# A change to a kernel

A Trainium2 kernel in raw Bass. Each change is traced through the code before it is run; then its result is given, and at the end why.

## The inputs

From the reference program:

~~~python
kernel_name = 'mk_xattn_ffn_d2_seqx_r4_e6f02d'
~~~

The reference program's inputs, by name, type and shape:

~~~text
x: float32 [64, 128, 512]
ctx_2048: float32 [64, 128, 512]
L0_ffn_w_up: float32 [1024, 512]
L0_ffn_w_down: float32 [512, 1024]
L1_ffn_workspace: float32 [16, 512]
L1_ffn_compete_w: float32 [16, 512]
L1_ffn_compete_b: float32 [16]
L1_ffn_write_w: float32 [512, 512]
L1_ffn_write_b: float32 [512]
L1_ffn_in_proj_w: float32 [1536, 512]
L1_ffn_in_proj_b: float32 [1536]
L1_ffn_out_proj_w: float32 [512, 512]
L1_ffn_out_proj_b: float32 [512]
L1_ffn_ig_w: float32 [1, 512]
L1_ffn_ig_b: float32 [1]
L1_ffn_norm_pre_w: float32 [512]
L1_ffn_norm_post_w: float32 [512]
~~~

## The kernel

This version passes the check below. Parts that the changes do not touch are left out, as marked.

~~~python
from contextlib import ExitStack
import concourse.bass as bass
from concourse import mybir
F32 = mybir.dt.float32
BF16 = mybir.dt.bfloat16
ALU = mybir.AluOpType
ACT = mybir.ActivationFunctionType
AX = mybir.AxisListType
def at_least(eng, sem, count):
    if isinstance(count, int) and count <= 0:
        return
    assert isinstance(count, int) or count.min_val >= 1
    eng.wait_ge(sem, count)
class Held:
    def __init__(self, eng, passed):
        self.eng, self.passed = eng, passed
    def wait_ge(self, sem, count):
        self.eng.wait_ge(sem, count)
        if not isinstance(count, int):
            self.eng.sem_inc(self.passed, 1)
class Semaphores:
    def __init__(self, nc, prefix, stack):
        self.nc, self.prefix, self.handles = nc, prefix, []
        stack.callback(self.clear)
    def __call__(self, name):
        self.handles.append(self.nc.alloc_semaphore(self.prefix + name))
        return self.handles[-1]
    def clear(self):
        self.nc.clear_and_free_semaphores(self.handles)
        self.nc.all_engine_barrier()
class Step:
    GROUPS, SLOTS = 128, 3
    def __init__(self, turn, k):
        self.turn, self.k = turn, k
    def exists(self, ahead):
        return not isinstance(self.turn, int) or 0 <= self.k + ahead < self.GROUPS
    def group(self, ahead):
        return self.turn * 6 + (self.k + ahead)
    def batch(self, ahead):
        return self.turn * 3 + (self.k + ahead) // 2
    def half(self, ahead):
        return (self.k + ahead) % 2
    def slot(self, ahead):
        return (self.k + ahead) // 2 % self.SLOTS
    def lap(self, ahead):
# ... lines 46 to 59 stand in the diff
    def __init__(self, nc, st, w_upT, w_downT, heads_out, recips, hadamard):
        def sb(name, shape, dt):
            return st.enter_context(nc.sbuf_tensor("w_" + name, shape, dt))
        sem = Semaphores(nc, "w_", st)
        KU, KD = w_upT.shape[0] // 128, w_downT.shape[0] // 128
        NU, ND = w_upT.shape[1], w_downT.shape[1]
        assert KU * NU == KD * ND
        self.N = KU * NU
        self.up_rows = w_upT.rearrange("(k p) n -> p k n", p=128)
        self.down_rows = w_downT.rearrange("(k p) n -> p k n", p=128)
        self.C1, self.RI = float(KU * 128) ** -0.5, float(KD * 128) ** -0.5
        self.rows = heads_out.rearrange("(b g) (j r) m -> b (g j) r m", g=2, r=32)
        self.recips, self.hadamard = recips, hadamard
        self.up, self.down = sb("up_ternary", [128, KU, NU], BF16), sb("down_ternary", [128, KD, ND], BF16)
        self.coef = sb("coef", [128, 2], F32)
        self.identf, self.identb = sb("identf", [128, 128], F32), sb("identb", [128, 128], BF16)
        self.had = sb("had", [128, 384], F32)
        self.sums, self.recip = sb("sums", [128, 4, 32], F32), sb("recip", [128, 4, 32], F32)
        self.rows_in = [[sb(f"{n}{i}", [128, 512], F32) for i in range(3)] for n in ("first_in", "second_in", "third_in")]
        self.sums_loaded, self.recips_stored = ([sem(f"{n}{i}") for i in range(4)] for n in ("sums_loaded", "recips_stored"))
        self.x_loaded, self.o_loaded, self.r_loaded = ([sem(f"{n}{i}") for i in range(4)] for n in ("x_loaded", "o_loaded", "r_loaded"))
        self.recip_done = sem("recip_done")
    def recip_rows(self, b):
        return self.recips[b].rearrange("(h o p) m -> h o (p m)", h=8, o=1).to_broadcast([8, 16, 512])
def attention0(nc, x, ctx, ctxT, ident, heads_out, ffn):
    B, C, M = x.shape
    D = 16
    H = C // D
    G = 4
    GROUPS = B * H // G
    NT = M // 128
    KROW = 6 * D
    KALL = KROW + 2
    EPS = 1e-5
    NB = Step.SLOTS
    SCALE = float(D) ** -0.5
    assert GROUPS == Step.GROUPS
    with ExitStack() as st:
        def sb(name, shape, dt):
# ... lines 99 to 165 left out
            elif s.exists(-back):
                pe.wait_ge(exp_done, s.group(-back) * SCORES + (before if before < TURN else before - 1) + 1)
        @block.sync
        def _(sp):
            held = Held(sp, sp_passed)
            def load_weights(j):
                c = j % 4
                src = ffn.up_rows[:, c:c + 1, :] if j % 8 < 4 else ffn.down_rows[:, 2 * c:2 * c + 2, :]
                sp.dma_start(w_in[:, c, :].rearrange("p (k n) -> p k n", k=src.shape[1]), src).then_inc(w_loaded[c], 16)
            def step(s):
                if 119 <= s.k:
                    sp.wait_ge(w_sums_done, s.k - 118)
                    load_weights(s.k - 115)
                if s.k == 117:
                    for j in range(4):
                        load_weights(j)
                    for p in range(2):
                        sp.wait_ge(out_stored[p], 16 * 4)
                    for b in range(4):
                        sp.dma_start(ffn.sums[:, b, :], ffn.rows[b, :, 16, :].rearrange("h (p m) -> h p m", m=32)).then_inc(ffn.sums_loaded[b], 16)
                if s.half(8) == 0 and s.exists(8):
                    b, i = s.batch(8), s.slot(8)
                    at_least(held, q_split_done, b - (NB - 1))
                    at_least(held, k_split_done, b - (NB - 1))
                    at_least(held, v_done, b - (NB - 1))
                    sp.dma_start(x_in[i][:, :], by_channel(x[b])).then_inc(x_loaded[i], 16)
                    sp.dma_start(c_in[i][:, :], by_channel(ctx[b])).then_inc(c_loaded[i], 16)
                    sp.dma_start(cT_in[i][:, :].rearrange("p (t c) -> p t c", t=NT), ctxT[b].rearrange("(t p) c -> p t c", p=128)).then_inc(cT_loaded[i], 16)
                if s.k == -7:
                    sp.dma_start(identf[:, :], ident).then_inc(ident_loaded, 16)
                    sp.dma_start(had[:, 0:128], ffn.hadamard).then_inc(ident_loaded, 16)
                if s.half(4) == 0 and s.exists(4):
                    b, i = s.batch(4), s.slot(4)
                    if s.k != -4:
                        held.wait_ge(q_split_done, b + 1)
                    held.wait_ge(k_split_done, b + 1)
                    at_least(held, scores_filled, (b - (NB - 1)) * (2 * SCORES))
                    if s.k != -4:
                        for n, part in enumerate((0, 0, 1, 1, 0, 2)):
# ... lines 205 to 211 stand in the diff
            sp.wait_ge(q_split_done, B)
            sp.wait_ge(k_split_done, B)
            sp.wait_ge(v_done, B)
            for b in range(FIRST):
                sp.dma_start(ffn.rows_in[0][b][:, :], x[b]).then_inc(ffn.x_loaded[b], 16)
                sp.dma_start(ffn.rows_in[1][b][:, :], ffn.rows[b, :, 0:16, :]).then_inc(ffn.o_loaded[b], 16)
                sp.wait_ge(ffn.recips_stored[b], 16)
                sp.dma_start(ffn.rows_in[2][b][:, :], ffn.recip_rows(b)).then_inc(ffn.r_loaded[b], 16)
            for j in range(12, 16):
                sp.wait_ge(w_ternary_done, j - 11)
                load_weights(j)
            for i in range(2):
                sp.wait_ge(out_stored[i], 16 * GROUPS // 2)
        @block.gpsimd
        def _(pool):
            pool.memset(neg_half[:, :], -0.5).then_inc(preset, 1)
            pool.wait_ge(preset, 1)
            pool.memset(V[0][:, :, :, D:2 * D], 1.0).then_inc(preset, 1)
            pool.wait_ge(preset, 2)
            held = Held(pool, pool_passed)
            LINKS = 9
            def step(s):
                if s.half(6) == 0 and s.exists(6):
                    b, i = s.batch(6), s.slot(6)
                    def link(n, ins):
                        ins.then_inc(pool_chain, 1)
                        held.wait_ge(pool_chain, b * LINKS + n)
                    held.wait_ge(moments_done, b + 1)
                    link(1, pool.tensor_scalar(var_eps[:, :], mean_var[:, i, 1:2], 1.0, EPS, ALU.mult, ALU.add))
                    if s.k == -4:
                        pool.wait_ge(q_split_done, 1)
                    link(2, pool.tensor_tensor(rstd[:, :], var_eps[:, :], neg_half[:, :], ALU.pow))
                    if s.k == -6:
                        pool.sem_inc(pool_chain, 4)
                if s.half(6) == 0 and s.exists(6) and s.k != -6:
                    b, i = s.batch(6), s.slot(6)
                    link(3, pool.tensor_scalar(z[:, :], x_in[i][:, :], mean_var[:, i, 0:1], rstd[:, :], ALU.subtract, ALU.mult))
                    at_least(held, Q_loaded[i], s.lap(6) * 96)
                    q = q_split[:, i]
                    link(4, pool.tensor_scalar(q[:, 0, :], z[:, :], 1.0, 0.0, ALU.mult, ALU.add))
                    link(5, pool.tensor_tensor(rest[:, 0, :], z[:, :], q[:, 0, :], ALU.subtract))
                    link(6, pool.tensor_scalar(q[:, 1, :], rest[:, 0, :], 1.0, 0.0, ALU.mult, ALU.add))
                    pool.tensor_tensor(q[:, 2, :], rest[:, 0, :], q[:, 1, :], ALU.subtract).then_inc(q_split_done, 1)
                    held.wait_ge(q_split_done, b + 1)
                if s.half(5) == 0 and s.exists(5):
                    b, i = s.batch(5), s.slot(5)
                    def link(n, ins):
                        ins.then_inc(pool_chain, 1)
                        held.wait_ge(pool_chain, b * LINKS + n)
                    held.wait_ge(c_loaded[i], s.lap(5) * 16 + 16)
                    at_least(held, K_loaded[i], s.lap(5) * 96)
                    k = k_split[:, i]
                    link(7, pool.tensor_scalar(k[:, 0, :], c_in[i][:, :], 1.0, 0.0, ALU.mult, ALU.add))
                    link(8, pool.tensor_tensor(rest[:, 1, :], c_in[i][:, :], k[:, 0, :], ALU.subtract))
                    link(9, pool.tensor_scalar(k[:, 1, :], rest[:, 1, :], 1.0, 0.0, ALU.mult, ALU.add))
                    pool.tensor_tensor(k[:, 2, :], rest[:, 1, :], k[:, 1, :], ALU.subtract).then_inc(k_split_done, 1)
                    held.wait_ge(k_split_done, b + 1)
                if s.k == -3:
                    for i in range(1, NB):
                        pool.memset(K[i][KROW:KALL, :, :], 1.0).then_inc(preset, 1)
                        pool.wait_ge(preset, 1 + 2 * i)
                        pool.memset(V[i][:, :, :, D:2 * D], 1.0).then_inc(preset, 1)
                        pool.wait_ge(preset, 2 + 2 * i)
                if s.half(3) == 0 and s.exists(3):
                    b, i = s.batch(3), s.slot(3)
                    held.wait_ge(cT_loaded[i], s.lap(3) * 16 + 16)
# ... lines 278 to 284 stand in the diff
            pool.tensor_tensor(w_root[:, :], w_scale[:, 1:2], w_half[:, :], ALU.pow).then_inc(w_root_done, 1)
        @block.vector
        def _(dve):
            held = Held(dve, dve_passed)
            def step(s):
                if s.exists(2):
                    g, p = s.group(2), s.half(2)
                    for u in range(2 * G):
                        dve.wait_ge(max_filled, g * (2 * G) + (u + 1))
                        dve.tensor_reduce(neg_max[:, p, 2 * u:2 * u + 2], max_ps[u % 2][:, :, :], AX.X, ALU.max,
                                          negate=True).then_inc(max_taken, 1)
                    dve.wait_ge(max_taken, g * (2 * G) + 2 * G)
                    at_least(dve, max_turned, g - 1)
                    dve.tensor_copy(max_parts[:, p, 0:G * NT], neg_max[:, p, :]).then_inc(max_hi_done, 1)
                    dve.wait_ge(max_hi_done, g + 1)
                    dve.tensor_tensor(max_parts[:, p, G * NT:2 * G * NT], neg_max[:, p, :], max_parts[:, p, 0:G * NT],
                                      ALU.subtract).then_inc(max_parts_done, 1)
                    dve.wait_ge(max_parts_done, g + 1)
                if s.half(7) == 0 and s.exists(7):
                    b, i = s.batch(7), s.slot(7)
                    dve.wait_ge(x_loaded[i], s.lap(7) * 16 + 16)
                    dve.bn_stats(stats[:, :], x_in[i][:, :]).then_inc(stats_done, 1)
                    at_least(dve, q_split_done, b - (NB - 1))
                    held.wait_ge(stats_done, b + 1)
                    dve.bn_aggr(mean_var[:, i, :], stats[:, :]).then_inc(moments_done, 1)
                    dve.wait_ge(moments_done, b + 1)
                if s.k == -7:
                    q = q_split[:, 0]
                    dve.wait_ge(pool_chain, 2)
                    dve.tensor_scalar(z[:, :], x_in[0][:, :], mean_var[:, 0, 0:1], rstd[:, :], ALU.subtract, ALU.mult).then_inc(first_chain, 1)
                    dve.wait_ge(first_chain, 1)
                    dve.tensor_copy(q[:, 0, :], z[:, :]).then_inc(first_chain, 1)
                    dve.wait_ge(first_chain, 2)
                    dve.tensor_tensor(rest[:, 0, :], z[:, :], q[:, 0, :], ALU.subtract).then_inc(first_chain, 1)
                    dve.wait_ge(first_chain, 3)
                    dve.tensor_copy(q[:, 1, :], rest[:, 0, :]).then_inc(first_chain, 1)
                    dve.wait_ge(first_chain, 4)
                    dve.tensor_tensor(q[:, 2, :], rest[:, 0, :], q[:, 1, :], ALU.subtract).then_inc(q_split_done, 1)
                if s.k == -5:
                    dve.memset(K[0][KROW:KALL, :, :], 1.0).then_inc(first_ones, 1)
                    dve.wait_ge(ident_loaded, 32)
                    dve.tensor_copy(identb[:, :], identf[:, :]).then_inc(ident_ready, 1)
                    dve.tensor_copy(had[:, 128:256], had[:, 0:128]).then_inc(ident_ready, 1)
                    dve.tensor_scalar(had[:, 256:384], had[:, 0:128], -1.0, None, ALU.mult).then_inc(ident_ready, 1)
                    dve.memset(w_ones[:, :], 1.0).then_inc(ident_ready, 1)
                if 118 <= s.k:
                    j = s.k - 118
                    dve.wait_ge(w_loaded[j % 4], j // 4 * 16 + 16)
                    dve.tensor_reduce(w_sums[:, j // 4, j % 4:j % 4 + 1], w_in[:, j % 4, :], AX.X, ALU.add,
                                      apply_absolute_value=True).then_inc(w_sums_done, 1)
                if 119 <= s.k < 119 + FIRST:
# ... lines 336 to 342 stand in the diff
            dve.tensor_scalar(w_scale[:, :], w_total[:, :], 1.0 / (128 * ffn.N), 1e-5, ALU.mult, ALU.max).then_inc(w_scale_done, 1)
            dve.wait_ge(w_scale_done, 1)
            dve.reciprocal(w_inv[:, :], w_scale[:, :]).then_inc(w_inv_done, 1)
            dve.wait_ge(w_inv_done, 1)
            for j in range(8):
                i, c = j // 4, j % 4
                dst = ffn.up[:, c, :] if i == 0 else ffn.down[:, 2 * c:2 * c + 2, :].rearrange("p k n -> p (k n)")
                dve.wait_ge(w_loaded[c], i * 16 + 48)
                dve.tensor_scalar(w_in[:, c, :], w_in[:, c, :], w_inv[:, i:i + 1], ROUND, ALU.mult, ALU.add).then_inc(w_rounded, 1)
                dve.wait_ge(w_rounded, j + 1)
                dve.tensor_scalar(w_in[:, c, :], w_in[:, c, :], ROUND - 1.0, ROUND + 1.0, ALU.max, ALU.min).then_inc(w_clipped, 1)
                dve.wait_ge(w_clipped, j + 1)
                dve.tensor_scalar(dst, w_in[:, c, :], ROUND, None, ALU.subtract).then_inc(w_ternary_done, 1)
            dve.tensor_scalar(w_step[:, :], w_scale[:, :], ffn.C1 * ffn.RI ** 0.5, None, ALU.mult).then_inc(w_step_done, 1)
            dve.wait_ge(w_step_done, 1)
            dve.tensor_scalar(w_floor[:, :], w_step[:, 0:1], 127.0e5 ** 0.5, None, ALU.mult).then_inc(w_floor_done, 1)
            dve.wait_ge(w_floor_done, 1)
            dve.reciprocal(ffn.coef[:, 0:1], w_floor[:, :]).then_inc(w_coef_done, 1)
            dve.wait_ge(w_root_done, 1)
            dve.tensor_scalar(ffn.coef[:, 1:2], w_step[:, 0:1], w_root[:, :], 1.0, ALU.mult, ALU.mult).then_inc(w_coef_done, 1)
            dve.wait_ge(w_coef_done, 2)
            dve.wait_ge(w_ternary_done, 8)
        @block.tensor
        def _(pe):
            def step(s):
                for k in range(SCORES):
                    if s.exists(0):
                        g, i = s.group(0), s.slot(0)
                        if k == 0 and s.k == 0:
                            pe.wait_ge(preset, 2 * NB)
                            pe.wait_ge(first_ones, 1)
                        if k == 0:
                            pe.wait_ge(max_rows_in_Q[s.half(0)], s.pair(0) * 32 + 32)
                        wait_ring(pe, s, use_of(k))
                        h, n = s.half(0) * G + k // NT, k % NT * 128
                        pe.matmul(ring(s, use_of(k))[:, :], K[i][:, h, n:n + 128], Q[i][:, h, :],
                                  start=True, stop=True).then_inc(scores_filled, 1)
                    if s.exists(1) and k == TURN - 1:
                        g, p = s.group(1), s.half(1)
                        pe.wait_ge(max_parts_done, g + 1)
                        if s.k == -1:
                            pe.wait_ge(ident_ready, 4)
                        wait_ring(pe, s, TURN)
                        pe.transpose(turned(s), max_parts[:, p, :], identb[:, :]).then_inc(max_turned, 1)
                    if s.exists(2) and k % 2 == 1:
                        g, i, u = s.group(2), s.slot(2), k // 2
                        if u == 0 and s.half(2) == 0:
                            pe.wait_ge(Q_loaded[i], s.lap(2) * 96 + 96)
                            pe.wait_ge(K_loaded[i], s.lap(2) * 96 + 96)
                        at_least(pe, max_taken, g * (2 * G) + (u - 1))
                        h = s.half(2) * G + u // 2
                        for j in range(2):
                            m = (u % 2 * 2 + j) * 128
                            last = pe.matmul(max_ps[u % 2][:, j, :], Q[i][0:KROW, h, m:m + 128], K[i][0:KROW, h, :],
                                             start=True, stop=True)
                        last.then_inc(max_filled, 1)
                    if s.k == 126 and k == 6:
                        pe.wait_ge(w_sums_done, 8)
                        pe.wait_ge(max_taken, GROUPS * 2 * G)
                        pe.matmul(max_ps[0][:, 0, 0:8], w_ones[:, :], w_sums[:, :, :].rearrange("p i j -> p (i j)"),
                                  start=True, stop=True).then_inc(w_total_filled, 1)
                    if s.exists(-1) and k % NT == NT - 1:
                        g, i, p, t = s.group(-1), s.slot(-1), s.half(-1), k // NT
                        if t == 0:
                            pe.wait_ge(exp_done, g * SCORES + SCORES)
                            pe.wait_ge(v_done, s.batch(-1) + 1)
                            at_least(pe, out_copied, g)
                        for j in range(G):
# ... lines 411 to 417 stand in the diff
                for k in range(SCORES):
                    if s.exists(0):
                        g, p = s.group(0), s.half(0)
                        if k < NT:
                            at_least(act, pv_done, (g - 2) * NT + (k + 1))
                        act.wait_ge(scores_filled, g * SCORES + (k + 1))
                        act.activation(P[p][k // NT][:, k % NT, :], ring(s, use_of(k))[:, :], ACT.Exp, scale=SCALE).then_inc(exp_done, 1)
                    if s.exists(-2) and k == 1:
                        g, p = s.group(-2), s.half(-2)
                        act.wait_ge(pv_done, g * NT + NT)
                        at_least(act, out_stored[p], s.pair(-2) * 16)
                        act.activation(out_sb[:, p, :], pv_ps[:, :], ACT.Copy).then_inc(out_copied, 1)
                    if s.exists(-2) and k == 3:
                        g, p = s.group(-2), s.half(-2)
                        act.wait_ge(out_copied, g + 1)
                        act.dma_start(heads_out[g], out_sb[:, p, :]).then_inc(out_stored[p], 16)
                    if s.exists(1) and k == TURN - 1:
                        g, p = s.group(1), s.half(1)
                        act.wait_ge(max_turned, g + 1)
                        at_least(act, max_rows_in_Q[p], s.pair(1) * 32)
                        act.activation(max_rows[:, p, :], turned(s), ACT.Copy).then_inc(max_rows_done, 1)
                    if s.exists(1) and k == TURN:
                        g, p, i = s.group(1), s.half(1), s.slot(1)
                        act.wait_ge(max_rows_done, g + 1)
                        for t in range(2):
                            act.dma_start(Q[i][KROW + t:KROW + t + 1, p * G:(p + 1) * G, :],
                                          max_rows[t * G * NT:(t + 1) * G * NT, p, :]).then_inc(max_rows_in_Q[p], 16)
# ... lines 445 to 451 stand in the diff
    def exists(self, back):
        return not isinstance(self.turn, int) or 0 <= self.k - back < self.n
    def batch(self, back):
        return self.turn * 8 + (self.k - back)
    def slot(self, back, slots):
        return (self.k - back) % slots
# ... lines 458 to 471 stand in the diff
    CK = C // 128
    up, down, coef = ffn.up, ffn.down, ffn.coef
    I = up.shape[2]
    IK = I // 128
    C1 = float(C) ** -0.5
    EPS = 1e-5
    rows, recips = ffn.rows, ffn.recips
    identf, identb, had = ffn.identf, ffn.identb, ffn.had
    sums, recip = ffn.sums, ffn.recip
    sums_loaded, recips_stored, recip_done = ffn.sums_loaded, ffn.recips_stored, ffn.recip_done
    with ExitStack() as st:
        def sb(name, shape, dt):
            return st.enter_context(nc.sbuf_tensor("b_" + name, shape, dt))
        sem = Semaphores(nc, "b_", st)
        x_in, o_in, r_in = (first + [sb(n, [128, C], F32)] for first, n in zip(ffn.rows_in, ("x_in3", "o_in3", "r_in3")))
        scaled = sb("scaled", [128, C], F32)
        x1 = sb("x1", [128, 8, C], F32)
        stats, mean_var = sb("stats", [128, 6], F32), sb("mean_var", [128, 8, 2], F32)
        var_eps, rstd = sb("var_eps", [128, 8], F32), sb("rstd", [128, 8], F32)
        shift = sb("shift", [128, 8], F32)
        neg_half = sb("neg_half", [128, 1], F32)
        z, za, zb = sb("z", [128, 2, C], F32), sb("za", [128, C], F32), sb("zb", [128, 2, C], F32)
        zT = [sb(f"zT{i}", [128, CK, 128], F32) for i in range(2)]
        amax1, v1, mul1 = sb("amax1", [128, 8], F32), sb("v1", [128, 8], F32), sb("mul1", [128, 8], F32)
        ek, kd = sb("ek", [128, 8], F32), sb("kd", [128, 8], F32)
        amax2, v2, mul2, out_mul = sb("amax2", [128, 8], F32), sb("v2", [128, 8], F32), sb("mul2", [128, 8], F32), sb("out_mul", [128, 8], F32)
        rnd1, q1 = sb("rnd1", [128, C], F32), sb("q1", [128, 2, C], BF16)
        q1T = [sb(f"q1T{i}", [128, CK, 128], BF16) for i in range(2)]
        relu, sq = sb("relu", [128, I], F32), sb("sq", [128, 2, I // 2], F32)
        ua = sb("ua", [128, I], F32)
        u = [sb(f"u{i}", [128, IK, 128], F32) for i in range(2)]
        rnd2, q2 = sb("rnd2", [128, 2, I], F32), sb("q2", [128, 2, I], BF16)
        q2T = [sb(f"q2T{i}", [128, IK, 128], BF16) for i in range(2)]
        x2 = sb("x2", [128, 2, C], F32)
        def ps(name, shape, dt):
            return st.enter_context(nc.psum_tensor("b_" + name, shape, dt))
        zT_ps, t1_ps = ps("zT_ps", [128, CK, 128], F32), ps("t1_ps", [128, C], F32)
        qT_ps, hT_ps = ps("qT_ps", [128, IK, 128], BF16), ps("hT_ps", [128, IK, 128], F32)
        t2_ps, out_ps = ps("t2_ps", [128, I], F32), ps("out_ps", [128, C], F32)
# ... lines 511 to 523 left out
        def _(sp):
# ... lines 525 to 540 left out
            def step(t):
# ... lines 542 to 551 left out
            pipeline(sp, B, 7, step, lead=10, ahead=4)
# ... lines 553 to 555 left out
        def _(pool):
# ... lines 557 to 559 left out
            def step(t):
# ... lines 561 to 597 left out
            pipeline(pool, B, 3, step, lead=10)
        @block.vector
        def _(dve):
# ... lines 601 to 606 left out
            def step(t):
# ... lines 608 to 687 left out
            pipeline(dve, B, 7, step, lead=10, ahead=4)
        @block.tensor
        def _(pe):
            def step(t):
# ... lines 692 to 719 left out
                if t.exists(6):
                    b, i = t.batch(6), t.slot(6, 2)
                    pe.wait_ge(q2_done, b + 1)
                    pe.wait_ge(q1T_done, min(b + 4, B) if isinstance(b, int) else b + 4)
# ... lines 724 to 742 left out
            pipeline(pe, B, 8, step, lead=10)
        @block.scalar
        def _(act):
            def step(t):
# ... lines 747 to 802 left out
            pipeline(act, B, 5, step, lead=10)
# ... lines 804 to 851 left out
def causal_attention(nc, x, ctx, ctxT, ident, after, causal_cols, x_out, w):
# ... lines 853 to 858 left out
    with ExitStack() as st:
# ... lines 860 to 902 left out
        def _(sp):
# ... lines 904 to 908 left out
            def step(t):
# ... lines 910 to 938 left out
            pipeline(sp, B, 5, step, ahead=16)
# ... lines 940 to 942 left out
        def _(pool):
# ... lines 944 to 949 left out
            def step(t):
# ... lines 951 to 987 left out
            pipeline(pool, B, 5, step, ahead=8)
        @block.vector
        def _(dve):
# ... lines 991 to 995 left out
            def step(t):
# ... lines 997 to 1070 left out
            pipeline(dve, B, 5, step, ahead=8)
        @block.tensor
        def _(pe):
# ... lines 1074 to 1076 left out
            def step(t):
                for c in range(CK):
# ... lines 1079 to 1102 left out
                    if t.exists(3) and c == 0:
                        b = t.batch(3)
                        pe.wait_ge(v_loaded[t.slot(3, 4)], t.lap(3, 4) * 16 + 16)
                        pe.wait_ge(qT_done, min(b + 2, B) if isinstance(b, int) else b + 2)
# ... lines 1107 to 1125 left out
            pipeline(pe, B, 5, step)
        @block.scalar
        def _(act):
            act.wait_ge(const_in, 48)
            def step(t):
                for c in range(CK):
                    if t.exists(3) and c % 2 == 1:
                        b, i = t.batch(3), t.slot(3, 2)
                        act.wait_ge(pT_filled, b * CK + c + 1)
                        act.activation(PT[i][:, c * G:(c + 1) * G, :], pT_ps[1][:, :, :], ACT.Copy).then_inc(pT_odd_done, 1)
                    if t.exists(1) and c == 2:
                        b, i = t.batch(1), t.slot(1, 2)
                        act.wait_ge(qT_filled, b + 1)
                        at_least(act, s_filled, (b - 1) * CK)
                        act.activation(qT[i][:, :, :], bank_a[:, :, :], ACT.Copy).then_inc(qT_done, 1)
                    if t.exists(2):
                        b, i = t.batch(2), t.slot(2, 2)
                        act.wait_ge(bias_done, b * CK + c + 1)
                        if c == 0:
                            at_least(act, pT_filled, (b - 1) * CK)
                            at_least(act, total_done, b - 3)
                        for g in range(G):
                            h = c * G + g
                            act.activation(P[:, i, h, :], s_ps[:, c % 2, g // 2, g % 2 * 128:g % 2 * 128 + 128], ACT.Exp, scale=SCALE, bias=bias[:, i, h:h + 1],
                                           accum_out=sums[:, t.slot(2, 4), h:h + 1]).then_inc(exp_done, 1)
                        if c == CK - 1:
                            at_least(act, masked_v_done, b - 3)
                            act.activation(masked[:, t.slot(2, 4), :], bias[:, i, :], ACT.Exp, bias=cols[:, 1:2]).then_inc(masked_done, 1)
            pipeline(act, B, 5, step)
class Unit:
    UNITS = 16
    def __init__(self, q, k, back):
        self.q, self.k = q, k - back
    def exists(self):
        return not isinstance(self.q, int) or 0 <= self.k < self.UNITS
    def n(self):
        return self.q * 4 + self.k
    def pair(self):
        return self.k % 2
    def second(self):
        return self.k % 4 >= 2
    def turn(self):
        return self.q + self.k // 4
# ... lines 1169 to 1180 stand in the diff
    S, K, H = 16, 4, 8
    D = C // H
    CK = C // 128
    NB = 8
    EPS, NORM_EPS = 1e-6, 1e-5
    SCALE = float(D) ** -0.5
    FAR = 3.0e38
    with ExitStack() as st:
        def sb(name, shape, dt=F32):
            return st.enter_context(nc.sbuf_tensor("d_" + name, shape, dt))
        def ps(name, shape, dt=F32):
            return st.enter_context(nc.psum_tensor("d_" + name, shape, dt))
        sem = Semaphores(nc, "d_", st)
        identf, cw_in, cw, pre_col, cb_col, bias_cols = w.identf, w.cw_in, w.cw, w.pre_col, w.cb_col, w.bias_cols
        write_sb, wk_sb, wv_sb, wq_sb, wo_sb = w.weights
        write_b_row, post_row, out_b_parts, ones_rows, neg_half = w.write_b_row, w.post_row, w.out_b_parts, w.ones_rows, w.neg_half
        X, x_ms, x_r, z_part, z_square = w.X, w.x_ms, w.x_r, w.z_part, w.z_square
        stats, moments, var_eps, rstd = w.stats, w.moments, w.var_eps, w.rstd
        lg, chosen, WT, vd, ws_in, y = w.lg, w.chosen, w.WT, w.vd, w.ws_in, w.y
        bq_wide, ws_first, junk2 = w.bq_wide, w.ws_first, w.junk2
        XT = [sb(f"XT{i}", [128, CK, NB, 128]) for i in range(2)]
        junk, x_sq = sb("junk", [128, C], BF16), sb("x_sq", [128, NB])
        lt = sb("lt", [128, 256])
        lr = sb("lr", [128, NB, S])
        lg_out = sb("lg_out", [128, 136])
        top, neg_top = sb("top", [128, 8]), sb("neg_top", [128, 1])
        is_top, e_top, w_raw, w_top = sb("is_top", [128, 128]), sb("e_top", [128, 128]), sb("w_raw", [128, 128]), sb("w_top", [128, 128])
        w_sum, w_inv = sb("w_sum", [128, 1]), sb("w_inv", [128, 1])
        g = sb("g", [128, 2, C])
        gT = sb("gT", [128, CK, NB, S])
        ws_sum, ws_sq, ws_ms, ws_r = sb("ws_sum", [128, C]), sb("ws_sq", [128, 1]), sb("ws_ms", [128, 1]), sb("ws_r", [128, 1])
        ws = [sb(f"ws{i}", [128, C]) for i in range(2)]
        ws_base = [ws_in, sb("ws_base1", [128, C])]
        wsT = sb("wsT", [128, CK, 128])
        kd = sb("kd", [128, CK, NB, S])
        s_bias = sb("s_bias", [128, NB, CK, 2 * S])
        A = sb("A", [128, CK, NB, CK, 2 * S])
        sc = sb("sc", [128, 2, 512])
        sc_max, sc_exp = sb("sc_max", [128, 2, 32]), sb("sc_exp", [128, 2, 512])
# ... lines 1220 to 1241 left out
        (ws_sq_done, ws_ms_done, ws_r_done, ws_done, ws_base_done, wsT_filled, wsT_done, kv_filled, kd_done, vd_done, bias_filled,
         bias_done, a_filled, a_done) = map(
            sem, ("ws_sq_done", "ws_ms_done", "ws_r_done", "ws_done", "ws_base_done", "wsT_filled", "wsT_done", "kv_filled",
                  "kd_done", "vd_done", "bias_filled", "bias_done", "a_filled", "a_done"))
        (sc_filled, sc_done, sc_max_done, sc_sub_done, sc_exp_done, sc_sum_done, sc_inv_done, att_done, attT_filled, attT_done) = map(
            sem, ("sc_filled", "sc_done", "sc_max_done", "sc_sub_done", "sc_exp_done", "sc_sum_done", "sc_inv_done", "att_done",
                  "attT_filled", "attT_done"))
        (vo_filled, vo_done, xb_filled, y_done, y_sq_done, y_ms_done, y_r_done, final_done) = map(
            sem, ("vo_filled", "vo_done", "xb_filled", "y_done", "y_sq_done", "y_ms_done", "y_r_done", "final_done"))
        sp_passed, pool_passed, dve_passed = sem("sp_passed"), sem("pool_passed"), sem("dve_passed")
        block = st.enter_context(nc.Block())
        USES = ([(xT_done, NB, i) for i in range(NB)] + [(lt_done, 1, 0), (lr_done, 1, 0), (lg_done, 1, 0), (wT_done, 1, 0)]
                + [(g_done, 2, i) for i in range(2)] + [(gT_done, 2, i) for i in range(2)]
                + [(ws_sum_done, 1, 0), (wsT_done, 1, 0), (kd_done, 1, 0), (vd_done, 2, 1)]
                + [(a_done, 2 * CK, i) for i in (2, 3, 6, 7)])
        (U_XT, U_LT, U_L, U_LG, U_WT, U_G, U_GT, U_WR, U_WST, U_K, U_V, U_A) = (0, 8, 9, 10, 11, 12, 14, 16, 17, 18, 19, 20)
        assert len(USES) % 3 == 0
        def bank(pe, u, use):
            if use >= 3:
                s, per, i = USES[use - 3]
                at_least(pe, s, u.n() * per + (i + 1))
            else:
                s, per, i = USES[use - 3 + len(USES)]
                at_least(pe, s, (u.n() - 1) * per + (i + 1))
            return F[use % 3]
        @block.sync
        def _(sp):
            held = Held(sp, sp_passed)
            for i in range(4):
                sp.sem_inc(out_stored[i], 16)
            sp.sem_inc(out_ready, 2)
            def step(f, u, after):
                if u.exists() and u.second():
                    i = u.pair()
                    def load_first(b):
                        held.wait_ge(out_stored[b % 4], u.eight() * 32 + (b // 4 * 16 + 16))
                        sp.dma_start(x_first[:, b % 4, :], x[u.eight() * NB + b]).then_inc(x_first_loaded[b % 4], 16)
                    def store(b):
                        held.wait_ge(out_ready, u.eight() * NB + (b + 3))
                        sp.dma_start(x_out[u.eight() * NB + b], x_first[:, b % 4, :]).then_inc(out_stored[b % 4], 16)
                    for b in range(4):
                        load_first(b)
                    for b in range(NB):
                        if not isinstance(u.q, int):
                            held.wait_ge(y_done, u.n() * NB + (b + 1))
                            sp.dma_start(X[i][:, b, :], x[(u.eight() + 2) * NB + b]).then_inc(x_loaded[i][b // 4], 16)
                        if b >= 1:
                            store(b - 1)
                        if 3 <= b < NB - 1:
                            load_first(b + 1)
                    store(NB - 1)
            units(sp, step)
            for i in range(4):
                sp.wait_ge(out_stored[i], 16 + 16 * B // 4)
        @block.gpsimd
        def _(pool):
            held = Held(pool, pool_passed)
            def rms(sq, ms, r, ms_done, r_done, count, cols):
                pool.tensor_scalar(ms, sq, 1.0 / C, EPS, ALU.mult, ALU.add).then_inc(ms_done, 1)
                held.wait_ge(ms_done, count)
                pool.tensor_tensor(r, ms, neg_half[:, 0:cols], ALU.pow).then_inc(r_done, 1)
                held.wait_ge(r_done, count)
            def step(f, u, after):
                if f.exists() and not f.second() and f.k != 0:
                    e = f.eight()
                    held.wait_ge(moments_done, e * NB + NB)
                    pool.tensor_scalar(var_eps[:, :], moments[:, :, 1], 1.0, NORM_EPS, ALU.mult, ALU.add).then_inc(eps_done, 1)
                    held.wait_ge(eps_done, e + 1)
                    at_least(held, z_done, e * NB)
                    pool.tensor_tensor(rstd[:, :], var_eps[:, :], neg_half[:, :], ALU.pow).then_inc(rstd_done, 1)
                    held.wait_ge(rstd_done, e + 1)
                    n = f.n()
                    at_least(held, x_ms_done, n)
                    pool.tensor_tensor(z_part[:, :], moments[:, :, 1], rstd[:, :], ALU.mult).then_inc(z_part_done, 1)
                    held.wait_ge(z_part_done, e + 1)
                    pool.tensor_tensor(z_square[:, :], z_part[:, :], rstd[:, :], ALU.mult).then_inc(z_square_done, 1)
                    held.wait_ge(z_square_done, e + 1)
                    at_least(held, lr_done, n)
                    pool.tensor_scalar(x_ms[:, :], z_square[:, :], 1.0, EPS, ALU.mult, ALU.add).then_inc(x_ms_done, 1)
                    held.wait_ge(x_ms_done, n + 1)
                    pool.tensor_tensor(x_r[:, :], x_ms[:, :], neg_half[:, :], ALU.pow).then_inc(x_r_done, 1)
                    held.wait_ge(x_r_done, n + 1)
                if f.exists() and f.second():
                    n = f.n()
                    held.wait_ge(x_sq_done, f.eight() * NB + NB)
                    at_least(held, lr_done, n)
# ... lines 1328 to 1352 left out
            def add_first(u, b):
                m = u.eight() * NB + b
                held.wait_ge(final_done, u.n() * NB + (b + 1))
                held.wait_ge(x_first_loaded[b % 4], (u.eight() * 2 + (b // 4 + 1)) * 16)
# ... lines 1357 to 1366 left out
            units(pool, step)
        @block.vector
        def _(dve):
            held = Held(dve, dve_passed)
            LINKS = 6
            def moments_of(f, half):
                e = f.eight()
                dve.wait_ge(x_loaded[f.pair()][half], f.turn() * 64 + 64)
# ... lines 1375 to 1382 left out
            def step(f, u, after):
# ... lines 1384 to 1410 left out
                def final(b):
                    m = u.n() * NB + b
                    dve.wait_ge(y_r_done, m + 1)
                    if u.second():
                        dve.wait_ge(out_ready, u.eight() * NB + (b + 1))
# ... lines 1416 to 1419 left out
                def normalise(batches):
                    dve.wait_ge(rstd_done, f.eight() + 1)
# ... lines 1422 to 1424 left out
                first = f.exists() and not f.second() and f.k != 0
                if first:
# ... lines 1427 to 1429 left out
                if first:
# ... lines 1431 to 1527 left out
            units(dve, step)
        @block.tensor
        def _(pe):
            pe.wait_ge(const_ready, 10)
            def step(f, u, after):
# ... lines 1533 to 1570 left out
                if f.exists():
# ... lines 1572 to 1574 left out
                    for b in range(NB):
                        if not f.second():
                            pe.wait_ge(z_done, f.eight() * NB + (b + 1))
# ... lines 1578 to 1637 left out
                if f.exists():
                    if isinstance(n, int) and n == 0:
# ... lines 1640 to 1682 left out
            units(pe, step)
        @block.scalar
        def _(act):
            act.wait_ge(small_in, 16 * (7 + 2 * NB))
            def step(f, u, after):
# ... lines 1688 to 1702 left out
                if f.exists() and f.second():
                    n, i, m = f.n(), f.pair(), f.eight() * NB
# ... lines 1705 to 1757 left out
                if f.exists():
# ... lines 1759 to 1761 left out
                    if f.second():
                        act.wait_ge(x_sq_done, f.eight() * NB + NB)
# ... lines 1764 to 1788 left out
            units(act, step)
# ... lines 1790 to 1842 left out
~~~

## The check

Each version is built for the chip and then run in the instruction-level simulator with its race detector on. The run must end, and the outputs must be finite and agree with the reference within bounds. A version can fail by a data race, a semaphore race, a deadlock, NaN or inf, wrong values, a read of memory that it has not written, or a refusal by the build. The simulator fills memory that was never written with NaN and refuses most reads of bytes that still belong to an earlier tile.

## Change 1, to the kernel above

~~~diff
--- before.py
+++ after.py
@@ -46,14 +46,8 @@
         return self.turn + (self.k + ahead) // 6
     def pair(self, ahead):
         return self.turn * 3 + (self.k + ahead) // 2
-def run_steps(eng, first, loop_from, loop_to, last, body):
-    assert (loop_to - loop_from) % 6 == 0
-    for k in range(first, loop_from):
-        body(Step(0, k))
-    with eng.Fori(0, (loop_to - loop_from) // 6) as turn:
-        for k in range(6):
-            body(Step(turn, loop_from + k))
-    for k in range(loop_to, last + 1):
+def run_steps(eng, first, last, body):
+    for k in range(first, last + 1):
         body(Step(0, k))
 ROUND = 1.5 * 2.0 ** 23
 class FfnState:
@@ -205,7 +199,7 @@
                             sp.dma_start(Q[i][n * D:(n + 1) * D, :, :], q_split[:, i, part, :]).then_inc(Q_loaded[i], 16)
                     for n, part in enumerate((0, 1, 0, 1, 2, 0)):
                         sp.dma_start(K[i][n * D:(n + 1) * D, :, :], k_split[:, i, part, :]).then_inc(K_loaded[i], 16)
-            run_steps(sp, -8, 2, 116, 126, step)
+            run_steps(sp, -8, 126, step)
             for b in range(FIRST):
                 sp.wait_ge(ffn.recip_done, b + 1)
                 sp.dma_start(ffn.recips[b], ffn.recip[:, b, :]).then_inc(ffn.recips_stored[b], 16)
@@ -278,7 +272,7 @@
                     at_least(held, pv_done, (b - (NB - 1)) * (2 * NT))
                     pool.tensor_scalar(V[i][:, :, :, 0:D], cT_in[i][:, :].rearrange("p (t h d) -> p t h d", t=NT, d=D), 1.0, 0.0,
                                        ALU.mult, ALU.add).then_inc(v_done, 1)
-            run_steps(pool, -6, 4, 118, 126, step)
+            run_steps(pool, -6, 126, step)
             pool.memset(w_half[:, :], 0.5).then_inc(preset, 1)
             pool.wait_ge(preset, 1 + 2 * NB)
             pool.wait_ge(w_scale_done, 1)
@@ -336,7 +330,7 @@
                     b = s.k - 119
                     dve.wait_ge(ffn.sums_loaded[b], 16)
                     dve.reciprocal(ffn.recip[:, b, :], ffn.sums[:, b, :]).then_inc(ffn.recip_done, 1)
-            run_steps(dve, -7, 1, 115, 125, step)
+            run_steps(dve, -7, 125, step)
             dve.wait_ge(w_total_filled, 1)
             dve.tensor_reduce(w_total[:, :], max_ps[0][:, 0, 0:8].rearrange("p (i j) -> p i j", i=2), AX.X, ALU.add).then_inc(w_total_done, 1)
             dve.wait_ge(w_total_done, 1)
@@ -411,7 +405,7 @@
                             last = pe.matmul(pv_ps[32 * j:32 * j + 32, :], V[i][:, t, p * G + j, :], P[p][j][:, t, :],
                                              start=(t == 0), stop=(t == NT - 1))
                         last.then_inc(pv_done, 1)
-            run_steps(pe, -2, 2, 122, 128, step)
+            run_steps(pe, -2, 128, step)
         @block.scalar
         def _(act):
             def step(s):
@@ -445,7 +439,7 @@
             act.wait_ge(q_split_done, 1)
             for n, part in enumerate((0, 0, 1, 1, 0, 2)):
                 act.dma_start(Q[0][n * D:(n + 1) * D, :, :], q_split[:, 0, part, :]).then_inc(Q_loaded[0], 16)
-            run_steps(act, -1, 4, 124, 129, step)
+            run_steps(act, -1, 129, step)
 class At:
     def __init__(self, turn, k, n):
         self.turn, self.k, self.n = turn, k, n
@@ -458,14 +452,7 @@
     def lap(self, back, slots):
         return self.turn * (8 // slots) + (self.k - back) // slots
 def pipeline(eng, n, depth, body, lead=8, ahead=0):
-    assert n % 8 == 0 and depth <= lead + 1
-    turns = (n - ahead - lead) // 8
-    for k in range(lead):
-        body(At(0, k, n))
-    with eng.Fori(0, turns) as turn:
-        for k in range(lead, lead + 8):
-            body(At(turn, k, n))
-    for k in range(lead + 8 * turns, n + depth):
+    for k in range(n + depth):
         body(At(0, k, n))
 def ternary_ffn(nc, x, ffn, x_out):
     B, T, C = x.shape
@@ -1169,12 +1156,7 @@
     def eight(self):
         return self.turn() * 2 + self.pair()
 def units(eng, body):
-    for k in range(2):
-        body(Unit(0, k, 0), Unit(0, k, 1), Unit(0, k, -1))
-    with eng.Fori(0, 3) as q:
-        for k in range(2, 6):
-            body(Unit(q, k, 0), Unit(q, k, 1), Unit(q, k, -1))
-    for k in range(14, 17):
+    for k in range(Unit.UNITS + 1):
         body(Unit(0, k, 0), Unit(0, k, 1), Unit(0, k, -1))
 def workspace_ffn(nc, x, w, x_out):
     B, T, C = x.shape
~~~

### Trace

1. Hunks in order.
- Hunk 1: `run_steps` loses `eng.Fori` and becomes a Python loop `for k in range(first, last + 1)` with `Step(0, k)`. It touches every index from `Step` and every semaphore count in `attention0`.
- Hunks 2 to 6: the calls for `sp` (-8..126), `pool` (-6..126), `dve` (-7..125), `pe` (-2..128) and `act` (-1..129) drop `loop_from` and `loop_to`. First and last steps are unchanged.
- Hunk 7: `pipeline` is unrolled as `range(n + depth)` with `At(0, k, n)`. `lead` and `ahead` become unused. It touches `ternary_ffn` and `causal_attention`.
- Hunk 8: `units` is unrolled as `range(Unit.UNITS + 1)` with `q = 0`. It touches `workspace_ffn`: `X`, `x_loaded`, `y_done`.
- In all hunks `turn` and `q` change from a register value to the int 0, so every `isinstance(..., int)` test can change branch. No buffer, bank or shape is added.

2. Do the `Step` indices agree? Old trip (turn, k) equals new step K = 6·turn + k.
- `group` is `turn * 6 + (k + ahead)` = K + ahead.
- `batch` and `pair` are `turn * 3 + (k + ahead) // 2` = (K + ahead) // 2, because 6·turn is even.
- `lap` is `turn + (k + ahead) // 6` = (K + ahead) // 6.
- `slot` has period 6 in k and `half` has period 2.
- For `sp`, old turn 0, k=2, ahead 8 gives b=5, slot 2. Old turn 10, k=4 gives b=36, slot 0, and new K=64 gives 72//2=36, slot 0. Old turn 18, k=7 is K=115.
All counts are the same numbers.

3. Does `exists` drop work inside the old loop range? It now tests `0 <= k + ahead < 128`.
- `sp`: K in 2..115, ahead 8 and 4, so at most 123.
- `pool`: K in 4..117, ahead 6, so at most 123.
- `dve`: K in 1..114, ahead 7, so at most 121.
- `pe`: K in 2..121, ahead -1..2, so 1..123.
- `act`: K in 4..123, ahead -2..1, so 2..124.
- In `wait_ring`, `elif s.exists(-back)` is true for `pe` at K ≥ 2 if back ≤ 2. Lines 99 to 165, which define `back`, are left out.
Nothing printed is dropped.

4. Do the tests on `s.k` now fire at steps that were inside the loop? In the old loop `s.k` was small. Now it is the true step.
- `sp`: `119 <= s.k` and `s.k == 117` lie above 115.
- `dve`: `118 <= s.k` and `119 <= s.k` lie above 114.
- `pool`: the tests are on -6, -4 and -3.
- `pe`: the tests are on 0, -1 and 126, all outside 2..121.
- `act`: the printed step has no test on `s.k`.
Each special step fires once, at the same place as before.

5. A constant at step 117 looks small: `sp.wait_ge(out_stored[p], 16 * 4)`. It guards `ffn.sums` for b in 0..3, that is groups 0..7, four stores per parity, 64 in all. Each store is held by `at_least(act, out_stored[p], s.pair(-2) * 16)` before the next copy on that parity, so only one store per semaphore is in flight. The wait sat at the unrolled step 117 before the change with the same count and the same preceding instructions, apart from those in step 6. It is consistent.

6. What goes with the loop? `Held.wait_ge` issued `sem_inc(self.passed, 1)` after a wait with a register count. With int counts these increments vanish on `sp`, `pool` and `dve`.
- The wait itself, `self.eng.wait_ge(sem, count)`, is the first line and remains.
- No printed line waits on `sp_passed`, `pool_passed` or `dve_passed`. The old prologue and epilogue already skipped the increment, so it does not count steps. It only follows register-count waits.
- Could the wait lose its ordering force? At K=64 `pool` does `link(4, ...)` with `held.wait_ge(pool_chain, b * 9 + 4)` for b=35, so 319, directly before `link(5, ...)`, which reads `q[:, 0, :]`. The static wait still stands between writer and reader.
- The loop branch is a sequencer instruction. Printed cross-engine dependencies rest on explicit waits, direct or through another engine, such as `at_least(held, v_done, b - (NB - 1))` before `cT_in[i]` is reloaded.
- `at_least` skips counts ≤ 0. In the old loop it asserted `min_val >= 1`, so no wait from that range is now skipped.

7. `pipeline`: old trip (turn, k) is K = 8·turn + k.
- `batch` = K − back. `lap` = turn·(8//slots) + (k − back)//slots = (K − back)//slots for slots dividing 8. The printed uses are 2 and 4, and the arrays have width 8.
- With B=64 (128 groups = B·8/4 gives B·H = 512, and H=8 from `h=8`), `lead=10, ahead=4` gives 6 turns, K 10..57. `lead=10` alone gives 6 turns as well. `lead=8` gives 7 turns, K 8..63. `ahead=16` gives 5 turns, K 8..47. `ahead=8` gives 6 turns, K 8..55.
- The old total range was 0..n+depth−1, which is the new range.
- `exists(back)` is true for K − back in 0..63, which `lead` and `ahead` were sized to give.
- `min(b + 4, B) if isinstance(b, int)`: at K=57, back 6, b=51 gives 55, and the min does not bite. `min(b + 2, B)`: at K=63, back 3, b=60 gives 62, the same as before.
Most step bodies here are left out. The printed branches agree.

8. `units`: the old loop covered K = 4q + k = 2..13, the prologue 0..1 and the epilogue 14..16. The new range is 0..16.
- `n`, `pair`, `second`, `turn` and `eight` depend only on K. `f.k != 0` is true for K ≥ 2 both ways.
- One branch does not depend on K: in the `sp` step, `if not isinstance(u.q, int):` guards `held.wait_ge(y_done, ...)` and `sp.dma_start(X[i][:, b, :], x[(u.eight() + 2) * NB + b]).then_inc(x_loaded[i][b // 4], 16)`.
- `u` is `Unit(q, k, 1)`, with unit number K−1. Under `u.second()` the old loop met units 2, 3, 6, 7, 10 and 11, with `eight` 0..5, and loaded eights 2..7. Units 14 and 15 in the epilogue skipped the load, since no eight 8 or 9 exists.
- Now `u.q` is always the int 0, so none of these 48 loads is issued.

9. Who waits on them? `moments_of` has `dve.wait_ge(x_loaded[f.pair()][half], f.turn() * 64 + 64)`.
- For turn 0 the count is 64. The printed `sp` code does not load eights 0 and 1, so these come from lines left out. This matches 4 loads × 16 per half.
- For unit 4 (turn 1, pair 0) the count is 128. The second 64 came from unit 2's loads b=0..3 for half 0 and b=4..7 for half 1.
- Likely no other source adds that 64: in the passing version the count reached 64 + 3·64 = 256 for turn 3 with these loads, if the other sources give 64 only.
- The call sites of `moments_of` are left out, but `pool` for `f.exists() and not f.second() and f.k != 0` waits for `moments_done` ≥ e·8 + 8, which is 24 at unit 4. So moments are needed for turn 1.
- `dve` stops at `x_loaded[0]` ≥ 128 with the value at 64. `pool` then stops at `moments_done`, `pe` at `z_done`, and `sp` at `out_ready`. Stale `X` is not consumed as the new batch, because the readers sit behind these waits.

10. Could the build refuse first? Unrolling multiplies the instruction count, about 128 steps per engine in `attention0`. The Trainium skill gives no limit on stream length. The semaphore values are those the loop already reached at run time, for example `scores_filled` 128·16 = 2048. SBUF and PSUM use is unchanged. No printed check fails.

11. Weighing. `attention0` and the two pipelines trace to the same waits and indices, with a small risk from the lost `passed` increments and from branches that are left out. The dropped `X` reload in `workspace_ffn` is certain on every schedule: `x_loaded` stays at 64 while `dve` needs 128. The forecast is a deadlock at the moments of unit 4.

Verdict before the run: it deadlocks (chance of passing: 3 in 100).

### Result

The version deadlocked.

~~~text
DeadlockException: Deadlock detected!
simulate(): machine quiescent with 8 timeline(s) still parked — deadlock:
  Core 0: DVE is stuck at I-48403 (EventSemaphore, just before kernel.py:1361): d0_x_loaded0_0 (Sem104) is 64 and must be >= 128. Everything found on this core that adds to it has run; SP I-35715 (DMACopy, kernel.py:925) is the last in program order.
  Core 0: PE is stuck at I-51231 (EventSemaphore, just before kernel.py:1662): d_vd_done (Sem155) is 6 and must be >= 8. DVE I-48418 (TensorTensor, kernel.py:1506) would add 1, but comes 10 instructions after I-48403, where DVE is stuck; 25 more instructions would add to it.
  Core 0: PL is stuck at I-46821 (TensorScalarPtr, kernel.py:1290): d0_moments_done (Sem109) is 16 and must be >= 24. DVE I-48409 (BNStatsAggregate, kernel.py:1364) would add 1, but comes 5 instructions after I-48403, where DVE is stuck; 47 more instructions would add to it.
  Core 0: SP is stuck at I-46342 (DMACopy, kernel.py:1263): d_out_ready (Sem125) is 10 and must be >= 11. PL I-46858 (TensorTensor, kernel.py:1339) would add 1, but comes 20 instructions after I-46821, where PL is stuck; 55 more instructions would add to it.
  Core 0: ACT is stuck at I-55833 (Activation, kernel.py:1769): d_a_filled (Sem158) is 30 and must be >= 32. PE I-51239 (Matmult, kernel.py:1662) would add 2, but comes 8 instructions after I-51231, where PE is stuck; 48 more instructions would add to it.
~~~

## Trying a fix

Steps 8 and 9 found it: DVE is parked on d0_x_loaded0_0 at 64, needing 128, since `if not isinstance(u.q, int):` in SP's `step` is now never true. A repair must restore the 48 loads for u.k 2, 3, 6, 7, 10, 11 and keep 14 and 15 out.

~~~diff
--- before.py
+++ after.py
@@ -1265,5 +1265,5 @@
                         load_first(b)
                     for b in range(NB):
-                        if not isinstance(u.q, int):
+                        if u.k < Unit.UNITS - 4:
                             held.wait_ge(y_done, u.n() * NB + (b + 1))
                             sp.dma_start(X[i][:, b, :], x[(u.eight() + 2) * NB + b]).then_inc(x_loaded[i][b // 4], 16)
~~~

Under `u.second()` the bound 12 selects units 2, 3, 6, 7, 10 and 11, so eights 2 to 7 are loaded and `x_loaded` climbs by 64 per turn to 256, as in the passing version. Each load keeps its `y_done` wait. The remaining risk is a left-out branch on integer type in `workspace_ffn`, or an ordering that the lost `passed` increments supplied, showing only after unit 4. The earlier phases already ran unrolled, so passing is likely. Chance of passing: 87 in 100.

The patched version passed the check.

The pass confirms that the bound 12 on `u.k` is enough, and it clears the forecast's two worries for the simulator: a left-out branch on integer type and the lost `passed` increments. The patched version was not run on a chip. The patch cures the fault: the dropped loads return behind their `y_done` wait. It gives up no part of the change, all loops stay unrolled, and no other printed place needs mending.

## Why change 1 failed

The rule comes from the code: a wait for a count can end only if the instructions that add to its semaphore are issued. Before the change, `isinstance(u.q, int)` also told the `Fori` range from the epilogue, so units 2, 3, 6, 7, 10 and 11 supplied the loads that later turns wait for. A chip would hang too (not run): the Trainium skill, Debugging Trainium Hangs, lists unsatisfiable semaphore waits as a cause of hangs.

The trace in hindsight. Steps 8 and 9 decided it. Step 9 is false on one engine: "`pe` at `z_done`"; PE is stuck on `d_vd_done`, 6 against 8. Its 24 for `moments_done` and the `sp` stop at `out_ready` match the message.

Step 9 rested on left-out lines for the first 64 and the calls of `moments_of`; the message bears out both. Steps 3, 6, 7 and 10 rested on left-out lines or open points too (`wait_ring`, the `passed` semaphores, the step bodies, stream length). The build accepted the unrolled streams, and the patched version touches none of these places and passes, which settles those doubts for the simulator only.

To carry over. When a hardware loop is unrolled into a Python loop, list every `isinstance(..., int)` test on the loop variable or on a value computed from it, and work out which steps it selected before. Where it stood for a range of steps, recount each semaphore that its branch incremented against the waits on it.
